# A change to a kernel

A Trainium2 kernel in Tile for eight cores. Each change is traced through the code before it is run; then its result is given, and at the end why.

## The inputs

From the reference program:

~~~python
kernel_name = 'mk_flamingo_gated_d1_seqx_r4_c3582e'
~~~

The reference program's inputs, by name, type and shape, before any split over the cores:

~~~text
x: bfloat16 [16, 256, 512]
ctx_1024: bfloat16 [16, 256, 256]
fside_BxSx2_0: bfloat16 [16, 256, 2]
g_xattn: bfloat16 [1]
g_ffn: bfloat16 [1]
L0_xattn_Wq: bfloat16 [512, 512]
L0_xattn_Wkv: bfloat16 [256, 1024]
L0_xattn_Wout: bfloat16 [512, 512]
L0_xattn_bout: bfloat16 [512]
L0_ffn_gate_w: bfloat16 [512, 8]
L0_ffn_up_w: bfloat16 [512, 2048]
L0_ffn_down_w: bfloat16 [2048, 512]
L0_ffn_expert_weight: bfloat16 [512, 512]
L0_ffn_ln_gamma: bfloat16 [512]
L0_ffn_ln_beta: bfloat16 [512]
~~~

## The kernel

This version passes the check below.

~~~python
import numpy as np
import ml_dtypes
import concourse.bass as bass
from concourse import mybir
from contextlib import ExitStack
BF = mybir.dt.bfloat16
F32 = mybir.dt.float32
ACT = mybir.ActivationFunctionType
OP = mybir.AluOpType
ENG = mybir.EngineType
NB = 2
NTOK = 256
EPS = 1e-5
def input_shard_spec():
    m = ("core_a", "core_b", "hbm")
    return {
        "x": (m, None, None),
        "ctx_1024": (m, None, None),
        "fside_BxSx2_0": (m, None, None),
    }
def _consts():
    cols = {}
    parts = []
    n = 0
    def put(name, a):
        nonlocal n
        a = np.asarray(a, np.float32)
        full = np.zeros((128, a.shape[1]), np.float32)
        full[: a.shape[0]] = a
        cols[name] = (n, n + a.shape[1])
        parts.append(full)
        n += a.shape[1]
    d = np.arange(128)
    put("ident", np.eye(128))
    freq = 10000.0 ** (-np.arange(4) / 4.0)
    f = np.zeros((2, 128))
    for i in range(128):
        r = i % 16
        f[r // 8, i] = freq[(r % 8) // 2] / (2 * np.pi) * (-1.0 if r % 2 == 0 else 1.0)
    rows = []
    rest = f.copy()
    for _ in range(3):
        h = rest.astype(ml_dtypes.bfloat16).astype(np.float64)
        rows.append(h)
        rest = rest - h
    fs = np.concatenate(rows + [np.zeros((2, 128))], 0)
    fc = fs.copy()
    fc[6, :] = 0.25
    put("fsin", fs)
    put("fcos", fc)
    even = ((d // 16) % 2 == 0).astype(np.float32)
    put("mask", np.stack([even, 1 - even], 1))
    return np.concatenate(parts, 1).astype(ml_dtypes.bfloat16), cols
def kernel(tc, ins, outs):
    nc = tc.nc
    out = outs[0]
    cdata, cc_ = _consts()
    cdram = nc.inline_tensor(cdata, name="consts_d")
    NCOL = cdata.shape[1]
    groups = [list(range(8))]
    with ExitStack() as st:
        P1 = st.enter_context(tc.tile_pool(name="one", bufs=1))
        PW = st.enter_context(tc.tile_pool(name="work", bufs=2))
        PP = st.enter_context(tc.tile_pool(name="probs", bufs=4))
        PS_L = st.enter_context(tc.tile_pool(name="psl", bufs=2, space=bass.MemoryType.PSUM))
        PS_M = st.enter_context(tc.tile_pool(name="psm", bufs=3, space=bass.MemoryType.PSUM))
        PS_1 = st.enter_context(tc.tile_pool(name="ps1", bufs=1, space=bass.MemoryType.PSUM))
        cst = P1.tile([128, NCOL], BF, name="cst")
        x = [P1.tile([128, 2, 512], BF, name=f"x{b}") for b in range(NB)]
        cx = [P1.tile([128, 2, 256], BF, name=f"cx{b}") for b in range(NB)]
        pos = P1.tile([128, NB, 2, 2], BF, name="pos")
        wq = P1.tile([128, 4, 512], BF, name="wq")
        wk = P1.tile([128, 2, 512], BF, name="wk")
        wv = P1.tile([128, 2, 512], BF, name="wv")
        wo = P1.tile([128, 4, 512], BF, name="wo")
        we = P1.tile([128, 4, 512], BF, name="we")
        wg = P1.tile([128, 4, 8], BF, name="wg")
        wu = [P1.tile([128, 4, 1024], BF, name=f"wu{i}") for i in range(2)]
        wd = [P1.tile([128, 8, 512], BF, name=f"wd{i}") for i in range(2)]
        gx = P1.tile([128, 1], BF, name="gx")
        gf = P1.tile([128, 1], BF, name="gf")
        bo = P1.tile([128, 512], BF, name="bo")
        gam = P1.tile([128, 512], BF, name="gam")
        bet = P1.tile([128, 512], BF, name="bet")
        def bc(ap):
            return ap.unsqueeze(0).to_broadcast([128] + list(ap.shape))
        def rows(ap):
            return ap.rearrange("(k p) n -> p k n", p=128)
        ld = nc.sync.dma_start
        kvv = rows(ins["L0_xattn_Wkv"])
        ld(out=cx[0][:], in_=rows(ins["ctx_1024"][0]))
        ld(out=x[0][:], in_=rows(ins["x"][0]))
        nc.scalar.dma_start(out=pos[:], in_=ins["fside_BxSx2_0"].rearrange("b (t p) d -> p b t d", p=128))
        nc.scalar.dma_start(out=cst[:], in_=cdram[:, :])
        ld(out=wk[:], in_=kvv[:, :, 0:512])
        ld(out=wq[:], in_=rows(ins["L0_xattn_Wq"]))
        ld(out=wv[:], in_=kvv[:, :, 512:1024])
        ld(out=cx[1][:], in_=rows(ins["ctx_1024"][1]))
        ld(out=x[1][:], in_=rows(ins["x"][1]))
        ld(out=gx[:], in_=bc(ins["g_xattn"][:]))
        ld(out=bo[:], in_=bc(ins["L0_xattn_bout"][:]))
        ld(out=wo[:], in_=rows(ins["L0_xattn_Wout"]))
        ld(out=wg[:], in_=rows(ins["L0_ffn_gate_w"]))
        ld(out=we[:], in_=rows(ins["L0_ffn_expert_weight"]))
        upv = rows(ins["L0_ffn_up_w"])
        dnv = rows(ins["L0_ffn_down_w"])
        for i in range(2):
            ld(out=wu[i][:], in_=upv[:, :, i * 1024:(i + 1) * 1024])
        ld(out=gf[:], in_=bc(ins["g_ffn"][:]))
        ld(out=gam[:], in_=bc(ins["L0_ffn_ln_gamma"][:]))
        ld(out=bet[:], in_=bc(ins["L0_ffn_ln_beta"][:]))
        for i in range(2):
            ld(out=wd[i][:], in_=dnv[:, 8 * i:8 * i + 8])
        def C(name):
            a, b = cc_[name]
            return cst[:, a:b]
        ident = C("ident")
        maskf = P1.tile([128, 2], F32, name="maskf")
        mhalf = P1.tile([128, 8], F32, name="mhalf")
        nc.gpsimd.memset(mhalf[:], -0.5)
        pos8 = P1.tile([128, NB, 2, 8], BF, name="pos8")
        nc.gpsimd.memset(pos8[:], 1.0)
        Va = P1.tile([128, NB, 2, 32, 17], BF, name="Va")
        nc.gpsimd.memset(Va[:, :, :, :, 16:17], 1.0)
        wqs = P1.tile([128, 4, 512], BF, name="wqs")
        wks = P1.tile([128, 2, 512], BF, name="wks")
        sint = P1.tile([128, NB, NTOK], BF, name="sint")
        cost = P1.tile([128, NB, NTOK], BF, name="cost")
        posT = P1.tile([8, NB * NTOK], BF, name="posT")
        MAGIC = 12582912.0
        xnT = P1.tile([128, NB, 4, NTOK], BF, name="xnT")
        cT = P1.tile([128, NB, 2, NTOK], BF, name="cT")
        QT = P1.tile([128, NB, 4, NTOK], BF, name="QT")
        KM = P1.tile([128, NB, 4, 2, NTOK], BF, name="KM")
        aT = P1.tile([128, NB, 4, NTOK], BF, name="aT")
        x2 = P1.tile([128, NB, 2, 512], F32, name="x2")
        xnT2 = P1.tile([128, NB, 4, NTOK], BF, name="xnT2")
        ysend = P1.tile([128, NB, 2, 512], BF, name="ysend")
        hT = P1.tile([128, 16, NTOK], BF, name="hT")
        recv = [[P1.tile([128, 8, 512], BF, name=f"recv{b}{t}") for t in range(2)] for b in range(NB)]
        tgx = P1.tile([128, 1], F32, name="tgx")
        tgf = P1.tile([128, 1], F32, name="tgf")
        gamt = P1.tile([128, 512], BF, name="gamt")
        bett = P1.tile([128, 512], F32, name="bett")
        bot = P1.tile([128, 512], F32, name="bot")
        vcopy = nc.vector.tensor_copy
        def acopy(o, i):
            nc.scalar.activation(o, i, ACT.Copy)
        def mmtile(shape, dt, name):
            return PS_M.tile(shape, dt, name=name, tag="mm")
        def swap(dst, src):
            for c in range(2):
                nc.gpsimd.tensor_copy(dst.rearrange("p k (i c) -> p k i c", c=2)[:, :, :, c],
                                      src.rearrange("p k (i c) -> p k i c", c=2)[:, :, :, 1 - c])
        def tables():
            for i in range(3):
                vcopy(pos8[:, :, :, 2 * i:2 * i + 2], pos[:])
            pp = mmtile([8, NB, 2, 128], BF, "pp")
            for b in range(NB):
                for t in range(2):
                    nc.tensor.transpose(pp[:, b, t, :], pos8[:, b, t, :], ident)
            vcopy(posT[:], pp[:].rearrange("p b t c -> p (b t c)"))
            for fn, tab in (("fcos", cost), ("fsin", sint)):
                tp = mmtile([128, NB * NTOK], F32, "tp")
                nc.tensor.matmul(tp[:], C(fn)[0:8, :], posT[:], start=True, stop=True)
                rn = PW.tile([128, NB * NTOK], F32, name="rn", tag="fw")
                nc.vector.tensor_scalar(rn[:], tp[:], MAGIC, MAGIC, OP.add, OP.subtract)
                rr = PW.tile([128, NB * NTOK], F32, name="rr", tag="fy")
                nc.vector.tensor_tensor(rr[:], tp[:], rn[:], OP.subtract)
                nc.scalar.activation(tab[:].rearrange("p b n -> p (b n)"), rr[:], ACT.Sin, scale=6.2831845)
        def layernorm_stats(src, nt, tag):
            st_ = PW.tile([128, nt, 6], F32, name="st", tag=tag + "st")
            mv = PW.tile([128, nt, 2], F32, name="mv", tag=tag + "mv")
            for t in range(nt):
                nc.vector.bn_stats(st_[:, t, :], src(t))
                nc.vector.bn_aggr(mv[:, t, :], st_[:, t, :])
            ve = PW.tile([128, nt], F32, name="ve", tag=tag + "ve")
            rs = PW.tile([128, nt], F32, name="rs", tag=tag + "rs")
            nc.gpsimd.tensor_scalar(ve[:], mv[:, :, 1], EPS, None, OP.add)
            nc.gpsimd.tensor_tensor(rs[:], ve[:], mhalf[:, 0:nt], OP.pow)
            return mv, rs
        def transposes(dst, src, n, cp):
            tp_ = mmtile([128, n, 128], BF, "tp_")
            for k in range(n):
                nc.tensor.transpose(tp_[:, k, :], src[:, k * 128:(k + 1) * 128], ident)
            cp(dst, tp_[:])
        def ctx_front(b):
            tp_ = mmtile([128, 2, NTOK], BF, "tpc")
            for t in range(2):
                for k in range(2):
                    nc.tensor.transpose(tp_[:, k, t * 128:(t + 1) * 128], cx[b][:, t, k * 128:(k + 1) * 128], ident)
            acopy(cT[:, b], tp_[:])
        fr = {}
        def x_stats(b):
            mv, rs = layernorm_stats(lambda t: x[b][:, t, :], 2, "l1")
            fr[b] = []
            for t in range(2):
                xn = PW.tile([128, 512], BF, name="xn")
                nc.vector.tensor_scalar(xn[:], x[b][:, t, :], mv[:, t, 0:1], rs[:, t:t + 1], OP.subtract, OP.mult)
                fr[b].append(xn)
        def x_front(b, t):
            transposes(xnT[:, b, :, t * 128:(t + 1) * 128], fr[b][t], 4, vcopy)
        def rope(wa, wb, nk, rhs, b, t):
            pr = mmtile([128, 2, NTOK], F32, "pr")
            for w_, o in ((wa, 0), (wb, 1)):
                for k in range(nk):
                    nc.tensor.matmul(pr[:, o, :], w_[:, k, t * 128:(t + 1) * 128], rhs[:, b, k, :],
                                     start=(k == 0), stop=(k == nk - 1))
            t1 = PW.tile([128, NTOK], BF, name="t1")
            t2 = PW.tile([128, NTOK], BF, name="t2")
            nc.vector.tensor_tensor(t1[:], pr[:, 0, :], cost[:, b, :], OP.mult)
            nc.vector.tensor_tensor(t2[:], pr[:, 1, :], sint[:, b, :], OP.mult)
            return t1, t2
        def k_proj(b, t):
            t1, t2 = rope(wk, wks, 2, cT, b, t)
            kk = PW.tile([128, NTOK], BF, name="kk")
            nc.vector.tensor_tensor(kk[:], t1[:], t2[:], OP.add)
            for e in range(2):
                nc.vector.tensor_scalar(KM[:, b, t, e, :], kk[:], maskf[:, e:e + 1], None, OP.mult)
        def q_proj(b, t):
            t1, t2 = rope(wq, wqs, 4, xnT, b, t)
            nc.vector.tensor_tensor(QT[:, b, t, :], t1[:], t2[:], OP.add)
        def v_proj(b, kt):
            pv = mmtile([128, 512], F32, "pv")
            for k in range(2):
                nc.tensor.matmul(pv[:], cT[:, b, k, kt * 128:(kt + 1) * 128], wv[:, k, :], start=(k == 0), stop=(k == 1))
            acopy(Va[:, b, kt, :, 0:16], pv[:].rearrange("p (h c) -> p h c", c=16))
        U_ps = {}
        an_ = {}
        def scores(b, t, e):
            lg = [PS_L.tile([128, 2, 2, NTOK], F32, name="lg", tag="lg") for _ in range(2)]
            for kt in range(2):
                for j in range(4):
                    r = slice(32 * j, 32 * j + 32)
                    nc.tensor.matmul(lg[j // 2][:, j % 2, kt, :], KM[r, b, t, e, kt * 128:(kt + 1) * 128], QT[r, b, t, :],
                                     start=True, stop=True, tile_position=(32 * j, 0))
            prs = []
            for jp in range(2):
                pr = PP.tile([128, 2, 2, NTOK], BF, name="pr_", tag="P")
                nc.scalar.activation(pr[:], lg[jp][:], ACT.Exp, scale=0.25)
                prs.append(pr)
            return prs
        def weigh(b, t, e, prs):
            if e == 0:
                U_ps[b, t] = PS_1.tile([128, 2, 8, 17], F32, name="U", tag="U")
            U = U_ps[b, t]
            for j in range(4):
                hh = 2 * j + e
                for qt in range(2):
                    for kt in range(2):
                        nc.tensor.matmul(U[:, qt, hh, :], prs[j // 2][:, j % 2, kt, qt * 128:(qt + 1) * 128],
                                         Va[:, b, kt, 8 * t + hh, :], start=(kt == 0), stop=(kt == 1),
                                         skip_group_check=True)
            if e == 1:
                R = PW.tile([128, 2, 8], F32, name="R")
                nc.vector.reciprocal(R[:], U[:, :, :, 16])
                an = PW.tile([128, 2, 8, 16], BF, name="an")
                nc.vector.tensor_tensor(an[:], U[:, :, :, 0:16], R[:].unsqueeze(3).to_broadcast([128, 2, 8, 16]), OP.mult)
                an_[b, t] = an
        def attn_T(b, t):
            tp_ = mmtile([128, NTOK], BF, "tpa")
            for qt in range(2):
                nc.tensor.transpose(tp_[:, qt * 128:(qt + 1) * 128], an_[b, t][:, qt].rearrange("p h c -> p (h c)"), ident)
            vcopy(aT[:, b, t, :], tp_[:])
        def prep(b):
            for t in range(2):
                nc.gpsimd.tensor_tensor(x2[:, b, t, :], x[b][:, t, :], bot[:], OP.add)
        def out_proj(b, t):
            po = mmtile([128, 512], F32, "po")
            for k in range(4):
                nc.tensor.matmul(po[:], aT[:, b, k, t * 128:(t + 1) * 128], wo[:, k, :], start=(k == 0), stop=(k == 3))
            nc.vector.scalar_tensor_tensor(x2[:, b, t, :], po[:], tgx[:, 0:1], x2[:, b, t, :], OP.mult, OP.add)
            mv, rs = layernorm_stats(lambda _: x2[:, b, t, :], 1, "l2")
            xn = PW.tile([128, 512], BF, name="xn2")
            nc.vector.tensor_scalar(xn[:], x2[:, b, t, :], mv[:, 0, 0:1], rs[:, 0:1], OP.subtract, OP.mult)
            fr[b, t] = xn
        def mid(b, t):
            transposes(xnT2[:, b, :, t * 128:(t + 1) * 128], fr[b, t], 4, vcopy)
            nc.gpsimd.tensor_tensor(x2[:, b, t, :], x2[:, b, t, :], bett[:], OP.add)
        Es = {}
        def expert(b, t):
            tk = slice(t * 128, (t + 1) * 128)
            pg = mmtile([128, 8], F32, "pg")
            for k in range(4):
                nc.tensor.matmul(pg[:], xnT2[:, b, k, tk], wg[:, k, :], start=(k == 0), stop=(k == 3))
            m8 = PW.tile([128, 8], F32, name="m8")
            nc.vector.max(m8[:], pg[:])
            s2 = PW.tile([128, 1], F32, name="s2")
            nc.vector.tensor_tensor(s2[:], m8[:, 0:1], m8[:, 1:2], OP.add)
            pe = mmtile([128, 512], F32, "pe")
            for k in range(4):
                nc.tensor.matmul(pe[:], xnT2[:, b, k, tk], we[:, k, :], start=(k == 0), stop=(k == 3))
            es = PW.tile([128, 512], F32, name="es", tag="fw")
            nc.scalar.activation(es[:], pe[:], ACT.Copy, scale=s2[:, 0:1])
            Es[b, t] = es
        def up(b, m2):
            ph = mmtile([128, 2, NTOK], F32, "ph")
            for mm in range(2):
                m = 2 * m2 + mm
                for k in range(4):
                    nc.tensor.matmul(ph[:, mm, :], wu[m // 8][:, k, (m % 8) * 128:(m % 8 + 1) * 128], xnT2[:, b, k, :],
                                     start=(k == 0), stop=(k == 3))
            r = PW.tile([128, 2, NTOK], BF, name="r")
            if b == 0:
                nc.vector.tensor_scalar(r[:], ph[:], 0.0, None, OP.max)
                nc.gpsimd.tensor_tensor(hT[:, 2 * m2:2 * m2 + 2, :], r[:], r[:], OP.mult)
            else:
                nc.scalar.activation(r[:], ph[:], ACT.Relu)
                nc.vector.tensor_tensor(hT[:, 2 * m2:2 * m2 + 2, :], r[:], r[:], OP.mult)
        pd_ = {}
        def down(b, t, part):
            if part == 0:
                pd_[b, t] = mmtile([128, 512], F32, "pd")
            pd = pd_[b, t]
            for k in range(8 * part, 8 * part + 8):
                nc.tensor.matmul(pd[:], hT[:, k, t * 128:(t + 1) * 128], wd[k // 8][:, k % 8, :],
                                 start=(k == 0), stop=(k == 15))
            if part == 0:
                return
            y = PW.tile([128, 512], F32, name="y", tag="fy")
            nc.vector.tensor_tensor(y[:], pd[:], Es[b, t][:], OP.add)
            mv, rs = layernorm_stats(lambda _: y[:], 1, "l3")
            yn = PW.tile([128, 512], BF, name="yn")
            nc.vector.tensor_scalar(yn[:], y[:], mv[:, 0, 0:1], rs[:, 0:1], OP.subtract, OP.mult)
            y2 = PW.tile([128, 512], BF, name="y2")
            nc.vector.tensor_tensor(y2[:], yn[:], gamt[:], OP.mult)
            nc.vector.tensor_tensor(ysend[:, b, t, :], y2[:], x2[:, b, t, :], OP.add)
        def send(b, t):
            rv = recv[b][t]
            with tc.collective(replica_groups=groups, shared_outs=[rv[:]], sems=1) as cc:
                (rs_,) = cc.sems
                inc = cc.remote_dma_broadcast_einops(rv[:], ysend[:, b, t, :], remote_sem=rs_, repeat="R p f -> S p R f")
                cc.wait_inc(rs_, inc, acquire=[rv[:]])
            ov = out.rearrange("(r b) (t p) d -> b t p r d", b=NB, p=128)
            nc.sync.dma_start(out=ov[b, t], in_=rv[:])
        with tc.manual_schedule(engines={ENG.PE}):
            swap(wks[:], wk[:])
            swap(wqs[:], wq[:])
            vcopy(maskf[:], C("mask"))
            tables()
            ctx_front(0)
            x_stats(0)
            k_proj(0, 0)
            x_front(0, 0)
            x_front(0, 1)
            q_proj(0, 0)
            nc.scalar.activation(tgx[:], gx[:], ACT.Tanh)
            nc.scalar.activation(tgf[:], gf[:], ACT.Tanh)
            nc.gpsimd.tensor_scalar(bot[:], bo[:], tgx[:, 0:1], None, OP.mult)
            prep(0)
            nc.gpsimd.tensor_scalar(gamt[:], gam[:], tgf[:, 0:1], None, OP.mult)
            nc.gpsimd.tensor_scalar(bett[:], bet[:], tgf[:, 0:1], None, OP.mult)
            prep(1)
            def attention(b, fill):
                prev = None
                for s in range(8):
                    t, e = s // 2, s % 2
                    prs = scores(b, t, e)
                    if prev is not None:
                        weigh(b, *prev)
                    for f in fill[s]:
                        f()
                    if prev is not None and prev[1] == 1:
                        attn_T(b, prev[0])
                    prev = (t, e, prs)
                weigh(b, *prev)
            L = lambda f, *a: (lambda: f(*a))
            fill0 = [
                [L(v_proj, 0, 0), L(v_proj, 0, 1), L(k_proj, 0, 1)],
                [L(q_proj, 0, 1), L(ctx_front, 1)],
                [L(k_proj, 0, 2), L(x_stats, 1), L(q_proj, 0, 2)],
                [L(k_proj, 0, 3), L(q_proj, 0, 3)],
                [L(x_front, 1, 0), L(x_front, 1, 1), L(k_proj, 1, 0)],
                [L(q_proj, 1, 0), L(v_proj, 1, 0), L(v_proj, 1, 1)],
                [L(k_proj, 1, 1), L(q_proj, 1, 1)],
                [L(k_proj, 1, 2), L(q_proj, 1, 2)],
            ]
            attention(0, fill0)
            fill1 = [
                [L(attn_T, 0, 3), L(k_proj, 1, 3), L(q_proj, 1, 3)],
                [L(out_proj, 0, 0), L(out_proj, 0, 1)],
                [L(mid, 0, 0), L(mid, 0, 1), L(up, 0, 0)],
                [L(up, 0, 1), L(up, 0, 2)],
                [L(up, 0, 3), L(up, 0, 4)],
                [L(up, 0, 5), L(up, 0, 6)],
                [L(up, 0, 7), L(expert, 0, 0)],
                [L(expert, 0, 1), L(down, 0, 0, 0)],
            ]
            attention(1, fill1)
            attn_T(1, 3)
            down(0, 0, 1)
            send(0, 0)
            out_proj(1, 0)
            out_proj(1, 1)
            down(0, 1, 0)
            down(0, 1, 1)
            send(0, 1)
            mid(1, 0)
            mid(1, 1)
            for m2 in range(8):
                up(1, m2)
            expert(1, 0)
            expert(1, 1)
            down(1, 0, 0)
            down(1, 0, 1)
            send(1, 0)
            down(1, 1, 0)
            down(1, 1, 1)
            send(1, 1)
~~~

## The check

Each version is built for the chip and then run in the instruction-level simulator with its race detector on. The run must end, and the outputs must be finite and agree with the reference within bounds. A version can fail by a data race, a semaphore race, a deadlock, NaN or inf, wrong values, a read of memory that it has not written, or a refusal by the build. The simulator fills memory that was never written with NaN and refuses most reads of bytes that still belong to an earlier tile. Tile gives a tile its slot at its first write; tiles of one tag take their slots in the order in which the code first writes them, while other ready work may be reordered; a deadlock over slots is found when the kernel is built.

## Change 1, to the kernel above

~~~diff
--- before.py
+++ after.py
@@ -225,6 +225,65 @@
             for k in range(2):
                 nc.tensor.matmul(pv[:], cT[:, b, k, kt * 128:(kt + 1) * 128], wv[:, k, :], start=(k == 0), stop=(k == 1))
             acopy(Va[:, b, kt, :, 0:16], pv[:].rearrange("p (h c) -> p h c", c=16))
+        Rall = P1.tile([128, NB, 4, 2, 8], F32, name="Rall")
+        ones1 = P1.tile([128, 1], BF, name="ones1")
+        nc.gpsimd.memset(ones1[:], 1.0)
+        LO, HI = 2.0 ** -64, 2.0 ** 64
+        def guard_flag(b):
+            Rb = Rall[:, b].rearrange("p t q h -> p (t q h)")
+            c = PW.tile([128, 64], F32, name="gc")
+            nc.vector.tensor_scalar(c[:], Rb, LO, HI, OP.max, OP.min)
+            bad = PW.tile([128, 64], BF, name="gbad")
+            bs = PW.tile([128, 1], F32, name="gbs")
+            nc.vector.scalar_tensor_tensor(bad[:], c[:], 1.0, Rb, OP.mult, OP.not_equal, accum_out=bs[:])
+            bb = PW.tile([128, 1], BF, name="gbb")
+            vcopy(bb[:], bs[:])
+            pf = mmtile([1, 1], F32, "pf")
+            nc.tensor.matmul(pf[:], bb[:], ones1[:], start=True, stop=True)
+            fl = PW.tile([1, 1], mybir.dt.int32, name="gfl")
+            vcopy(fl[:], pf[:])
+            return fl
+        def guard(b, fl):
+            rv = nc.values_load(fl[0:1, 0:1], engines=(ENG.PE, ENG.Activation, ENG.DVE, ENG.Pool, ENG.SP), min_val=0, max_val=8192)
+            with tc.If(rv > 0):
+                with tc.For_i(0, 4, 1) as t:
+                    qf = PW.tile([128, NTOK], BF, name="qf", tag="qf")
+                    vcopy(qf[:], QT[:, b, bass.ds(t, 1), :].rearrange("p o n -> p (o n)"))
+                    kf = PW.tile([128, 2, NTOK], BF, name="kf", tag="kf")
+                    vcopy(kf[:], KM[:, b, bass.ds(t, 1), :, :].rearrange("p o e n -> p (o e) n"))
+                    vf = PW.tile([128, 2, 8, 17], BF, name="vf", tag="vf")
+                    vcopy(vf[:], Va[:, b, :, bass.ds(t * 8, 8), :])
+                    for qt in range(2):
+                        qs = slice(qt * 128, qt * 128 + 128)
+                        U = mmtile([128, 8, 17], F32, "Uf")
+                        for hh in range(8):
+                            j, e = hh // 2, hh % 2
+                            r = slice(32 * j, 32 * j + 32)
+                            ps = mmtile([128, NTOK], F32, "fs")
+                            nc.tensor.matmul(ps[:], qf[r, qs], kf[r, e, :],
+                                             start=True, stop=True, tile_position=(32 * j, 0))
+                            mx = PW.tile([128, 1], F32, name="fmx")
+                            nc.vector.tensor_reduce(mx[:], ps[:], mybir.AxisListType.X, OP.max)
+                            nm = PW.tile([128, 1], F32, name="fnm")
+                            nc.vector.tensor_scalar(nm[:], mx[:], -0.25, None, OP.mult)
+                            pr = PW.tile([128, NTOK], BF, name="fpr", tag="fpr")
+                            nc.scalar.activation(pr[:], ps[:], ACT.Exp, bias=nm[:], scale=0.25)
+                            pt = mmtile([128, 2, 128], BF, "fpt")
+                            for kt in range(2):
+                                nc.tensor.transpose(pt[:, kt, :], pr[:, kt * 128:kt * 128 + 128], ident)
+                            ptc = PW.tile([128, 2, 128], BF, name="fptc", tag="fptc")
+                            vcopy(ptc[:], pt[:])
+                            for kt in range(2):
+                                nc.tensor.matmul(U[:, hh, :], ptc[:, kt, :],
+                                                 vf[:, kt, hh, :],
+                                                 start=(kt == 0), stop=(kt == 1), skip_group_check=True)
+                        R = PW.tile([128, 8], F32, name="fR")
+                        nc.vector.reciprocal(R[:], U[:, :, 16])
+                        an = PW.tile([128, 8, 16], BF, name="fan")
+                        nc.vector.tensor_tensor(an[:], U[:, :, 0:16], R[:].unsqueeze(2).to_broadcast([128, 8, 16]), OP.mult)
+                        tp_ = mmtile([128, 128], BF, "ftp")
+                        nc.tensor.transpose(tp_[:], an[:].rearrange("p h c -> p (h c)"), ident)
+                        vcopy(aT[:, b, bass.ds(t, 1), qs].rearrange('p o n -> p (o n)'), tp_[:])
         U_ps = {}
         an_ = {}
         def scores(b, t, e):
@@ -252,10 +311,10 @@
                                          Va[:, b, kt, 8 * t + hh, :], start=(kt == 0), stop=(kt == 1),
                                          skip_group_check=True)
             if e == 1:
-                R = PW.tile([128, 2, 8], F32, name="R")
-                nc.vector.reciprocal(R[:], U[:, :, :, 16])
+                R = Rall[:, b, t]
+                nc.vector.reciprocal(R, U[:, :, :, 16])
                 an = PW.tile([128, 2, 8, 16], BF, name="an")
-                nc.vector.tensor_tensor(an[:], U[:, :, :, 0:16], R[:].unsqueeze(3).to_broadcast([128, 2, 8, 16]), OP.mult)
+                nc.vector.tensor_tensor(an[:], U[:, :, :, 0:16], R.unsqueeze(3).to_broadcast([128, 2, 8, 16]), OP.mult)
                 an_[b, t] = an
         def attn_T(b, t):
             tp_ = mmtile([128, NTOK], BF, "tpa")
@@ -376,9 +435,10 @@
                 [L(k_proj, 1, 2), L(q_proj, 1, 2)],
             ]
             attention(0, fill0)
+            FL = []
             fill1 = [
-                [L(attn_T, 0, 3), L(k_proj, 1, 3), L(q_proj, 1, 3)],
-                [L(out_proj, 0, 0), L(out_proj, 0, 1)],
+                [L(attn_T, 0, 3), L(k_proj, 1, 3), L(q_proj, 1, 3), lambda: FL.append(guard_flag(0))],
+                [lambda: guard(0, FL[0]), L(out_proj, 0, 0), L(out_proj, 0, 1)],
                 [L(mid, 0, 0), L(mid, 0, 1), L(up, 0, 0)],
                 [L(up, 0, 1), L(up, 0, 2)],
                 [L(up, 0, 3), L(up, 0, 4)],
@@ -388,6 +448,8 @@
             ]
             attention(1, fill1)
             attn_T(1, 3)
+            FL.append(guard_flag(1))
+            guard(1, FL[1])
             down(0, 0, 1)
             send(0, 0)
             out_proj(1, 0)
~~~

### Trace

1. Hunks in order.
 - After `v_proj`: new P1 tiles `Rall` [128,2,4,2,8] F32 and `ones1` [128,1] BF; `guard_flag(b)` with PW tiles `gc`, `gbad`, `gbs`, `gbb`, `gfl` and a [1,1] PSUM tile of tag "mm"; `guard(b, fl)` with a register load on five engines, `tc.If`, `tc.For_i(0, 4, 1)`, PSUM tiles `Uf`, `fs`, `fpt`, `ftp` all of tag "mm", and PW copies.
 - `weigh`: the reciprocal goes to `Rall[:, b, t]` instead of PW tile `R`.
 - `fill1[0]` gains `guard_flag(0)`; `fill1[1]` begins with `guard(0, FL[0])`.
 - After `attn_T(1, 3)`: `guard_flag(1)` and `guard(1, FL[1])`.

2. `Rall` coverage. Does `guard_flag(b)` read an unwritten slice? The writer is `nc.vector.reciprocal(R, U[:, :, :, 16])` at e == 1. For b=0, s=1,3,5,7 are consumed by `weigh` at s=2,4,6 and by the trailing `weigh(b, *prev)`, so t=0,1,2,3 are all written before `attention(1, ...)` begins. `guard_flag(0)` is traced in s=0 of attention 1. For b=1 the trailing weigh writes t=3, and `guard_flag(1)` follows it. Each slice is 2x8, and 4x2x8 = 64 matches `gc` [128,64]. All bytes are written first.

3. `weigh` after the edit. `R` is an AP of shape [128,2,8]; `R.unsqueeze(3).to_broadcast([128, 2, 8, 16])` is the old shape. The multiply has one PSUM tensor, `U`, and one SBUF tensor. `Rall` is a different slice for each (b,t), so nothing rewrites a slice in use.

4. Flag arithmetic. `tensor_scalar` with max 2^-64 then min 2^64 leaves an ordinary reciprocal unchanged. Multiplying by 1.0 and comparing not_equal with `Rb` gives 0. Operands are both SBUF at partition 0, so the Trainium skill's VectorE hang over differing quadrants does not arise. `bs` holds the accumulator output. What operation the accumulator uses is not printed; a sum of zeros is 0. At most 64 per partition is exact in BF.

5. Flag matmul. `bb` [128,1] as lhsT and `ones1` [128,1] as rhs give [1,1]; the maximum is 128*64 = 8192, equal to `max_val=8192`. The operands are BF and the output F32 in PSUM. `ones1` is memset by gpsimd before, to SBUF. VectorE copies PSUM to int32 SBUF, and `values_load` reads `fl[0:1, 0:1]` from SBUF, which the pool engine may touch.

6. Does the branch run? Sums of exponentials of drawn logits would have to leave 2^-64..2^64 for rv > 0. With layer-normalised inputs and `scale=0.25` that is unlikely, and the passing kernel takes those exponentials without a maximum. So the body is probably built but not executed. It still has to be built and have slots.

7. PSUM slots for `guard(0)`. psl holds 2 tiles of 4 KiB, 4 banks; psm 3; ps1 1: all 8 banks, and the diff adds no pool or tag there. First writes by code: fs0, fpt0, Uf, fs1, fpt1, ... `Uf` is first written by `nc.tensor.matmul(U[:, hh, :], ptc[:, kt, :], ...` with hh=0, after `vcopy(ptc[:], pt[:])`. At that time fs0 has had its last reader (Exp) and fpt0 its copy. So `Uf` holds one slot and at most one more is strictly needed. Middle trip hh=4 (j=2, e=0): fs4, then fpt4 after the Exp that reads fs4. Last hh=7, then `ftp` once `Uf` has been divided.

8. `guard(1)` with a held slot. `down(0, 0, 0)` in `fill1[7]` opens `pd_[0, 0]`, whose last reader is in `down(0, 0, 1)` after `guard(1, FL[1])`. Does the branch starve? `pd` holds 1 of 3 slots, leaving 2. fs0 takes one and fpt0 the other; when `Uf` is first written both are done. `Uf` takes one, and fs1, fpt1, fs2 follow each other through the last one, each waiting only for a reader that precedes it in data order. `tpa` and `pf` were released by copies before the If. The need is pd + Uf + 1 = 3, exactly the slots. This relies on slots coming from a free pool, not a fixed rotation; with released tiles available there is no cycle.

9. Other tiles live over the branch. In `guard(0)` at s=1, `weigh(1, 0, 0, ...)` has opened `U_ps[1, 0]` in ps1, and `prs` of (0,1) holds two of four "P" slots. The branch uses neither tag. Even if `fan` shared a tag with `an`, `an_[0, 3]` was consumed by `attn_T(0, 3)` in `fill1[0]`, and `an_[1, 3]` by `attn_T(1, 3)`.

10. Accumulation bits in `Uf`. Each hh does start at kt=0 and stop at kt=1 before hh+1 starts. The Trainium skill's PSUM page says a first matmul clears the bits of the whole bank but not data; finished heads keep their data.

11. Shapes and partitions. For t=0, t=2 and t=3: `QT[:, b, bass.ds(t, 1), :]` is [128,1,256] into [128,256]; KM is [128,1,2,256] into [128,2,256]; Va at `t * 8` = 0, 16, 24 with 8 heads of 32 gives [128,2,8,17]. `qf[r, qs]` [32,128] with `kf[r, e, :]` [32,256] fills `fs` [128,256] F32, 1 KiB in one bank. Row tile 32j agrees with the operands' start partition. `fpt` is BF from BF `pr`. The destination `aT[..., qs]` is [128,128]. Successive row tiles go to separate `fs` tiles, and a slot is reused only after its Exp.

12. Order of the aT rewrite. `attn_T(0, 0..3)` precede `guard(0)`, and `out_proj(0, 0)` follows in the same list; for b=1, `attn_T(1, 3)` precedes and `out_proj(1, 0)` follows. Tile tracks these accesses. `FL[0]` is appended in s=0 and evaluated in s=1 by the lambda.

13. Space. P1 totals roughly 158 kB, PW 24 kB and PP 8 kB before; the change adds about 8 kB. About 198 kB stands against about 208 KiB, with some 15 kB to spare.

14. Control flow inside `manual_schedule(engines={ENG.PE})` is decided by unseen builder code. The sends come after both Ifs or sit outside them, so no collective lies in a branch.

15. Forecast: no certain fault is found. The riskiest new access is tag "mm" inside `guard(1)` while `pd_[0, 0]` is held; it closes because `vcopy(ptc[:], pt[:])` precedes the first write of `Uf`. The residue is a builder objection to the branch and loop under manual scheduling. A pass is expected.

Verdict before the run: it passes the check (chance of passing: 70 in 100).

### Result

The version deadlocked.

~~~text
concourse.bass_interp.DeadlockException: Deadlock detected!
Tile fs_1594 (needed by I-1574, BassTileConditionalBlock from kernel.py::248) is waiting for a slot of tag 'mm' of pool 'psm' (bufs=3); only 1 of that tag's slots is held (by pd_1517), but this control-flow block can't start until as many are free as its body uses.
If the tiles on a line above must be live at the same time, raise bufs= for their tag or give some of them another tag.
Core 0, ins I-1849, InstMatmult from kernel.py::375 deadlocked waiting for instruction I-1574, BassTileConditionalBlock from kernel.py::248 to start in instruction I-1849
Core 0, ins I-1850, InstMatmult from kernel.py::375 deadlocked waiting for instruction I-1849, InstMatmult from kernel.py::375 to start in instruction I-1850
Core 0, ins I-1851, InstMatmult from kernel.py::375 deadlocked waiting for instruction I-1850, InstMatmult from kernel.py::375 to start in instruction I-1851
Core 0, ins I-1858, InstTensorTensor from kernel.py::380 deadlocked waiting for instruction I-1856, InstMatmult from kernel.py::375 to complete in instruction I-1858
Core 0, ins I-1861, InstBNStats from kernel.py::175 deadlocked waiting for instruction I-1858, InstTensorTe
~~~

## Trying a fix

The message says that the conditional block I-1574 (line 248) cannot start until as many "mm" slots are free as its body uses; pd_1517 holds 1 of 3. The 2 left are too few, so the body needs all 3. `down(0, 0, 0)` in `fill1[7]` opens `pd_[0, 0]`; only the `y` addition in `down(0, 0, 1)` releases it. The change's added `guard(1, FL[1])` stands between them. PE order puts matmul I-1849 (line 375) behind the block; I-1850 and I-1851 follow, and addition I-1858 (line 380) waits for I-1856: a cycle. The message is cut at I-1861. A repair can close `pd_[0, 0]` before the branch. Moving `down(0, 0, 1)` ahead does so without another PSUM bank, of which none is left. `guard(0)` has no open accumulation.

~~~diff
--- before.py
+++ after.py
@@ -449,7 +449,7 @@
             attention(1, fill1)
             attn_T(1, 3)
+            down(0, 0, 1)
             FL.append(guard_flag(1))
             guard(1, FL[1])
-            down(0, 0, 1)
             send(0, 0)
             out_proj(1, 0)
~~~

With `down(0, 0, 1)` first, its addition releases `pd_[0, 0]`, and `pf` is released by its copy, so all three "mm" slots can be free before the second branch. `guard(1)` still precedes `out_proj(1, 0)`, which reads `aT`, and every send still follows it. No space is added. The remaining risk is a fault that the deadlock hid, in the register load, the loop body or the race check. A pass is likely. Chance of passing: 80 in 100.

The patched version passed the check.

The pass bears out that `pd_[0, 0]`, held across the second branch, was the fault, and that the deadlock hid no second fault that this check reports; the patched version was not run on a chip. Closing `pd_[0, 0]` before the branch is one repair and not the only one: opening it after the branch would also keep it from spanning the block. The patch cures the fault and keeps the whole change. It gives up having the flag of `guard_flag(1)` computed ahead of the last eight `down` matmuls. The branch was probably not taken, so its arithmetic stays unproven. `guard(0)` needs no mending.

## Why change 1 failed

The deciding rule comes from the message: a control-flow block cannot start until as many slots are free as its body uses. The body of `with tc.If(rv > 0):` draws `Uf`, `fs`, `fpt` and `ftp` from "mm", and `manual_schedule(engines={ENG.PE})` keeps PE in code order. The split `down` also stands in the original kernel, where no conditional block lay inside the life of `pd`.

The build stops while the instructions are being ordered, so no program exists and nothing reaches a chip.

The trace in hindsight. Step 8 went wrong. It found the right place, `pd_[0, 0]` held across `guard(1, FL[1])`, and then counted slots as if the body's tiles were placed one by one: "The need is pd + Uf + 1 = 3, exactly the slots." It assumed without checking that the block could begin with fewer slots free than its body uses. A `tc.If` is scheduled as one discrete unit, so its body's slots must be available at entry. With three slots for the body and one for `pd`, the need is 4 against `bufs=3`.

Step 7 used the same tile-by-tile count for `guard(0)`. Its conclusion survives, because no "mm" tile is open across that block. The patched version gives `guard(1)` the same condition.

Step 14 left control flow under manual scheduling to unseen builder code, yet the printed PE order already puts `down(0, 0, 1)` behind the block. Step 15 then named this spot as the riskiest and closed it with `vcopy(ptc[:], pt[:])`, which lies inside the body and cannot help the block start.

To carry over. When a conditional block is put into a kernel with pooled tiles, list every tile of the body's tags that is written before the block and last read after it, and check that as many slots are left free at entry as the body uses, which can be more than the fewest its tiles could share.
